# A change to a kernel

A Trainium2 kernel in raw Bass. Each change is traced through the code before it is run; then its result is given, and at the end why.

## The inputs

From the reference program:

~~~python
kernel_name = 'mk_decoder_preln_d2_seqx_r8_2bd516'
~~~

The reference program's inputs, by name, type and shape:

~~~text
x: float32 [16, 128, 128]
ctx_1024: float32 [16, 128, 128]
mask_Bx1xS2_if1: int32 [16, 1, 128]
mask_Bx1xSxS2_if1: int32 [16, 1, 128, 128]
L0_attn_w_ln_z: float32 [128, 128]
L0_attn_b_ln_z: float32 [128]
L0_attn_w_dt: float32 [128, 128]
L0_attn_b_dt: float32 [128]
L0_attn_w_y: float32 [128, 128]
L0_attn_b_y: float32 [128]
L0_attn_w_yact: float32 [128, 128]
L0_attn_b_yact: float32 [128]
L0_attn_h0: float32 [128]
L0_attn_w_fc: float32 [512, 128]
L0_attn_b_fc: float32 [512]
L0_attn_w_fcact: float32 [512, 128]
L0_attn_b_fcact: float32 [512]
L0_attn_w_out: float32 [128, 512]
L0_attn_b_out: float32 [128]
L0_attn_g_sio: float32 [128]
L0_attn_g_ffn: float32 [128]
L0_xattn_Wq: float32 [128, 128]
L0_xattn_bq: float32 [128]
L0_xattn_Wk: float32 [128, 128]
L0_xattn_bk: float32 [128]
L0_xattn_Wv: float32 [128, 128]
L0_xattn_bv: float32 [128]
L0_xattn_Wo: float32 [128, 128]
L0_xattn_bo: float32 [128]
L0_ffn_shared_gate: float32 [256, 128]
L0_ffn_shared_up: float32 [256, 128]
L0_ffn_shared_down: float32 [128, 256]
L0_ffn_gate_w: float32 [8, 128, 256]
L0_ffn_up_w: float32 [8, 128, 256]
L0_ffn_down_w: float32 [8, 256, 128]
L0_ffn_router_w: float32 [8, 128]
L0_ffn_routing_bias: float32 [8]
L1_attn_Wq: float32 [128, 128]
L1_attn_bq: float32 [128]
L1_attn_Wk: float32 [128, 128]
L1_attn_bk: float32 [128]
L1_attn_Wv: float32 [128, 128]
L1_attn_bv: float32 [128]
L1_attn_Wo: float32 [128, 128]
L1_attn_bo: float32 [128]
L1_xattn_Wv: float32 [128, 128]
L1_xattn_Wk: float32 [128, 128]
L1_xattn_Wq: float32 [128, 128]
L1_xattn_Wo: float32 [128, 128]
L1_xattn_bo: float32 [128]
L1_ffn_waff: float32 [8, 128]
L1_ffn_W1: float32 [8, 128, 512]
L1_ffn_b1: float32 [8, 512]
L1_ffn_W2: float32 [8, 512, 128]
L1_ffn_b2: float32 [8, 128]
L1_ffn_affinity_threshold: float32 []
~~~

## The kernel

This version passes the check below. Parts that the changes do not touch are left out, as marked.

~~~python
import concourse.bass as bass
from concourse import mybir
from contextlib import ExitStack, contextmanager
B, S, D, H = 16, 128, 128, 16
DH = D // H
NBLK = 4
GB = B // NBLK
BT = GB * S
NPAIR = NBLK // 2
NSTEP = 8
SB = B // NSTEP
ST = SB * S
# ... lines 13 to 24 left out
HB = B // 2
NT0 = (HB * S * TOPK + E0 * (S - 1)) // S
# ... lines 27 to 30 left out
STAGES = ["ctx", "sio", "ffn", "qp0", "ac0", "po0", "moe0", "qp1", "ac1", "po1", "qp2", "ac2", "po2",
# ... lines 32 to 49 left out
class Chain:
    def __init__(self, eng, sem, settled=None):
        self.eng, self.sem, self.base, self.k, self.settled = eng, sem, 0, 0, settled
    def settle(self):
        self.eng.sem_inc(self.settled, 1)
# ... lines 55 to 59 left out
    def __call__(self, ins, settle=False):
# ... lines 61 to 63 left out
        if settle:
            self.settle()
# ... lines 66 to 73 left out
def program(nc, t):
    f32, bf16, i32 = mybir.dt.float32, mybir.dt.bfloat16, mybir.dt.int32
    ALU, ACT, AX = mybir.AluOpType, mybir.ActivationFunctionType, mybir.AxisListType
    with ExitStack() as ctx:
# ... lines 78 to 85 left out
        x0_scr = [nc.dram_tensor("x0_scr%d" % h, (NT0 * S, D), f32, kind="Internal").ap() for h in range(2)]
# ... lines 87 to 105 left out
        halves = sb("halves", [128, 2, 4 * B])
        eps_tile = sb("eps_tile", [128, GB]); inv_d = sb("inv_d", [128, GB])
        keymask = sb("keymask", [B, S], bf16); one_row = sb("one_row", [H, ST], bf16)
        bn = sb("bn", [128, GB, 6]); mv_b = sb("mv_b", [128, GB, 2]); mv = sb("mv", [128, B, 2]); rstd = sb("rstd", [128, B])
        rr = sb("rr", [128, B]); r2 = sb("r2", [128, B]); ssq = sb("ssq", [128, B])
        ps_a = sb("ps_a", [128, GB]); ps_b = sb("ps_b", [128, GB])
        xn_tm = sb("xn_tm", [128, 2, GB, D]); nT = sb("nT", [128, 2, BT])
        wa = sb("wa", [128, 2, 2 * BT]); wb = sb("wb", [128, 2, 2 * BT])
        f = sb("f", [128, 6, BT])
        parts = sb("parts", [128, 2, NPART, BT], bf16)
        oT = sb("oT", [128, 2, BT])
        stack = sb("stack", [128, 4, H * ST], bf16)
        qflat = [stack[:, 0, :], stack[:, 1, :], wb[:, :, :].rearrange("p a n -> p (a n)").bitcast(bf16)]
        kflat = [stack[:, 2, :], stack[:, 3, :], f[:, 0:4, :].rearrange("p a n -> p (a n)").bitcast(bf16)]
        qst = [x.rearrange("p (h t) -> p h t", h=H) for x in qflat]
        kst = [x.rearrange("p (h t) -> p h t", h=H) for x in kflat]
        v0x = sb("v0x", [128, B, H, VC]); v2x = sb("v2x", [128, B, H, VC])
        vx = [v0x, v0x, v2x]
        attnT = y_tok
        negm = sb("negm", [128, H, SB]); mp = sb("mp", [128, 2, H, SB], bf16); mT = sb("mT", [64, S], bf16)
        rec = sb("rec", [128, H]); o_tok = sb("o_tok", [128, 2, H, DH])
        qn = sb("qn", [128, S]); top8 = sb("top8", [128, 8]); selT = sb("selT", [128, B, H])
        sel = sb("sel", [128, S])
        rl = sb("rl", [128, B, E0]); pr = sb("pr", [128, B, E0])
        pick = sb("pick", [128, 4, B * E0])
        junk = [pick[:, k, :] for k in range(4)]
        top_p = sb("top_p", [128, 2, B]); wts = sb("wts", [128, 2, B]); wsum = sb("wsum", [128, B])
        num = sb("num", [128, B, E1]); aff = sb("aff", [128, B, E1]); oh = sb("oh", [128, B, E1])
        a1 = sb("a1", [128, B, E1]); wn = sb("wn", [128, E1]); own = sb("own", [128, B]); mx = sb("mx", [128, B])
        xnorm = sb("xnorm", [128, B]); asum = sb("asum", [128, 1]); capv = sb("capv", [128, 1])
        negthr = sb("negthr", [128, 1]); rank = sb("rank", [128, B])
        affT = sel; ohT = sb("ohT", [128, S])
        b2s = qn
        step128 = sb("step128", [128, B])
        tile_no = sb("tile_no", [128, NT])
        out_row = sb("out_row", [128, B])
        rt = selT[:, :, :].rearrange("p b h -> p (b h)")
        tot_e, tiles_e, end_e, start_e, base_e = (rt[:, k * E1:(k + 1) * E1] for k in range(5))
        pos, pos_i = rt[:, 48:64], rt[:, 64:80].bitcast(i32)
        te = rt[:, 80:80 + NT + 6]
        pair, pair_i = rt[:, 112:112 + NT + 3], rt[:, 144:144 + NT + 3].bitcast(i32)
        tot_s, cum_s, excl_s, off_s = (f[:, 2, k * S:(k + 1) * S] for k in range(4))
        gb = rl[:, :, :].rearrange("p b e -> p (b e)")[:, 0:E1 * 4]
        hot = [pick[:, k, :].rearrange("p (b e) -> p b e", e=E0) for k in range(2)]
        cand = pick[:, 2, :].rearrange("p (b e) -> p b e", e=E0)
        disp0 = pick[:, 3, :]
        r0 = selT[:, :, :].rearrange("p b h -> p (b h)")
        tot_g, tiles_g, end_g, start_g, base_g = (r0[:, k * 2 * E0:(k + 1) * 2 * E0] for k in range(5))
        pos0, pos0_i = r0[:, 80:112], r0[:, 112:144].bitcast(i32)
        te0, te0_i = r0[:, 144:144 + 2 * NT0], r0[:, 192:192 + 2 * NT0].bitcast(i32)
        tot0, cum0, excl0, off0 = (f[:, 2, k * S:(k + 1) * S] for k in range(4))
        over0, ended0 = f[:, 3, 0:S], f[:, 3, S:S + 2 * NT0 * E0]
        room = stack[:, :, :].rearrange("p a n -> p (a n)").bitcast(f32)
        xs0 = room[:, 0:2 * NT0 * D].rearrange("p (t d) -> p t d", d=D)
        second = room[:, 2 * NT0 * D:(2 * NT0 + B) * D].rearrange("p (b d) -> p b d", d=D)
        late_nT = f[:, 0:2, :]
        low = stack[:, 0:2, :].rearrange("p a n -> p (a n)").bitcast(f32)
        high = stack[:, 2:4, :].rearrange("p a n -> p (a n)").bitcast(f32)
        b1_bc = low.rearrange("p (e n) -> p e n", e=E1)
        idle_e = high[:, 0:E1 * D].rearrange("p (e d) -> p e d", e=E1)
        xs = high[:, E1 * D:].rearrange("p (t d) -> p t d", t=NT)
        ys = f[:, :, :].rearrange("p k n -> p (k n)").rearrange("p (t d) -> p t d", t=NT)
        mask_i = wa[:, :, :].rearrange("p a n -> p (a n)").bitcast(i32).rearrange("p (b s) -> p b s", b=B)
        km_all = y_tok[:, :, :].rearrange("p b d -> p (b d)").bitcast(i32)
        km_i = wb[0:B, 0, 0:S].bitcast(i32)
        aff_rows = wa[:, :, :].rearrange("p a n -> p (a n)").rearrange("p (b s) -> p b s", b=B)
        v_batch = [f[:, 4, j * 256:j * 256 + (H - 1) * VC + 32] for j in range(2)]
        o_wide = f[:, 5, :]
        ps = ctx.enter_context(nc.psum_tensor("ps", [128, 8, 512], f32))
        T, U = ps[:, 0, :], ps[:, 1, :]
        A = [ps[:, 2, :], ps[:, 3, :]]
        Bk = [ps[:, 4:6, :], ps[:, 6:8, :]]
        BF = [b.rearrange("p a n -> p (a n)") for b in Bk]
        hT = Handoff(sem, "bankT", 1, dict(moe1=NT, ctx=4, sio=8, ffn=8, qp0=4, ac0=40, po0=4, moe0=4, qp1=8, ac1=40,
                                            po1=4, qp2=4, ac2=40, po2=4, aff=4, route=2))
        hU = Handoff(sem, "bankU", 1, dict(ctx=4, sio=4, ac0=16, moe0=2, qp1=2, ac1=16, ac2=16, aff=4, route=3))
        hA = Handoff(sem, "bankA", 2, dict(ctx=8, sio=4, ffn=4, ac0=64, moe0=4, qp1=4, ac1=64, ac2=64, moe1=NT))
        hB = Handoff(sem, "bankB", 2, dict(ctx=4, sio=4, ffn=16, qp0=4, ac0=32, po0=4, moe0=8, qp1=4, ac1=32,
                                           po1=4, qp2=4, ac2=32, po2=4, route=2))
        hXN = Handoff(sem, "xn_tm", 2, dict(ctx=4, sio=4, ffn=4, qp0=4, qp1=4, qp2=4, aff=4, moe1=NT))
        hNT = Handoff(sem, "nT", 2, dict(ctx=4, sio=4, ffn=4, qp0=4, moe0=2, qp1=4, qp2=4, aff=4, moe1=NT))
        hWA = Handoff(sem, "wa", 2, dict(sio=4, ffn=16, ac0=32, moe0=4, ac1=32, ac2=32, moe1=NT))
        hWB = Handoff(sem, "wb", 2, dict(sio=4, ffn=16, moe0=4, moe1=NT))
        hOT = Handoff(sem, "oT", 2, dict(sio=4, ffn=4, po0=4, po1=4, po2=4))
        half = dict(ctx=4, qp0=2, qp1=4, qp2=2)
        hP = [Handoff(sem, "parts%d" % s, 1, half, unit=P_UNIT) for s in range(2)]
        hO = Handoff(sem, "o_tok", 2, dict(ac0=16, ac1=16, ac2=16))
        hFV = [Handoff(sem, "to_split%d" % s, 1, half) for s in range(2)]
        hF45 = Handoff(sem, "f45", 2, dict(sio=4, qp1=4))
        hVB = Handoff(sem, "v_batch", 2, dict(ac0=16, ac1=16, ac2=16))
        hOW = Handoff(sem, "o_wide", 1, dict(ac0=16, ac1=16, ac2=16))
        hG = Handoff(sem, "gelu", 2, dict(moe1=NT))
# ... lines 198 to 203 left out
        dve_chain = sem("dve_chain"); pool_chain = sem("pool_chain"); act_chain = sem("act_chain")
        pool_settled = sem("pool_settled"); dve_settled = sem("dve_settled"); pe_settled = sem("pe_settled")
        stats_done = sem("stats_done"); rstd_done = sem("rstd_done")
# ... lines 207 to 220 left out
        rows_back = [sem("rows_back%d" % n) for n in range(NBLK)]; moe0_done = sem("moe0_done")
# ... lines 222 to 229 left out
        ys_raw = sem("ys_raw"); ys_ready = sem("ys_ready"); ys_stored = sem("ys_stored"); gathered = [sem("gathered%d" % k) for k in range(NBLK)]
        x_done = sem("x_done"); out_stored = sem("out_stored")
        def blk(tile, b, n=GB):
            return tile[:, bass.ts(b, n), :]
# ... lines 234 to 243 left out
        N0 = 2 * NT0
        PER = -(-NT0 // G0)
        def group(k):
            h, lo = k // PER, k % PER * G0
            return h, h * NT0 + lo, min(G0, NT0 - lo)
        def group_of(x):
            h, i = x // NT0, x % NT0
# ... lines 251 to 257 left out
        STAT = {s: 4 * k for k, s in enumerate(["sio", "qp0", "moe0", "qp1", "qp2", "aff"])}
# ... lines 259 to 268 left out
        def split(eng, link, stage, s, u, rope, keys=None):
            v, r, part = f[:, 2 * s, :], f[:, 2 * s + 1, :], parts[:, s]
            eng.wait_ge(hFV[s].filled, hFV[s].at(stage, u))
            link.settle()
            if rope:
                link(eng.tensor_tensor(v, v, r, ALU.add), settle=True)
            if keys is not None:
                link(eng.scalar_tensor_tensor(out=v, in0=keys, scalar=0.0, in1=v, op0=ALU.not_equal, op1=ALU.mult),
                     settle=True)
            eng.wait_ge(hP[s].freed, hP[s].free(stage, u))
            link.settle()
            link(eng.tensor_copy(part[:, 0, :], v), settle=True)
            link(eng.tensor_tensor(r, v, part[:, 0, :], ALU.subtract), settle=True)
            link(eng.tensor_copy(part[:, 1, :], r), settle=True)
            link.release(eng.tensor_tensor(part[:, 2, :], r, part[:, 1, :], ALU.subtract),
                         hP[s].filled, hP[s].at(stage, u), hFV[s].freed)
        block = ctx.enter_context(nc.Block())
        @block.sync
        def _(sp):
# ... lines 288 to 291 left out
            for b in range(NBLK):
# ... lines 293 to 327 left out
            def routed_transfers():
                for h in range(2):
                    sp.wait_ge(slots_scattered[h], 16 * HB * TOPK)
                    for k, (lo, hi) in enumerate(((0, G0), (G0, NT0))):
                        sp.dma_start(xs0[:, h * NT0 + lo:h * NT0 + hi, :],
                                     x0_scr[h][lo * S:hi * S].rearrange("(r p) d -> p r d", p=S))\
                          .then_inc(slots_loaded[h][k], 16)
                for k in range(2 * PER):
                    h, lo, n = group(k)
                    sp.wait_ge(slot_out, lo + n)
                    row = (lo - h * NT0) * S
                    sp.dma_start(x0_scr[h][row:row + n * S].rearrange("(r p) d -> p r d", p=S), xs0[:, lo:lo + n, :])\
                      .then_inc(slots_stored[h], 16)
            def attention_loads(a, queries, keys):
                stage, per = "qp%d" % a, len(queries) + len(keys)
                store_pair(stage, 0, queries, keys)
                if a == 1:
                    sp.wait_ge(moe0_done, 1)
# ... lines 346 to 358 left out
            for i in range(NPAIR):
# ... lines 360 to 378 left out
            for h in range(2):
                sp.dma_start(x0_scr[h].rearrange("(r p) d -> p r d", p=S),
                             sel[:, :].unsqueeze(1).broadcast_to([128, NT0, D])).then_inc(zero0_stored, 16)
            attention_loads(0, [q_scr[0]], [])
            routed_transfers()
            attention_loads(1, [q_scr[1]], [k_scr[1]])
            attention_loads(2, [q_scr[2]], [])
            sp.wait_ge(stack_freed, 3 * NSTEP + 3)
            sp.dma_start(low, t["b1"].rearrange("e n -> (e n)").partition_broadcast(128)).then_inc(b1_loaded, 16)
            sp.wait_ge(xs_scattered, 16 * B)
            for k, (lo, hi) in enumerate(((0, 4), (4, NT))):
                sp.dma_start(xs[:, lo:hi, :], xs_scr[lo * S:hi * S].rearrange("(r p) d -> p r d", p=S))\
                  .then_inc(xs_loaded[k], 16)
            with sp.Fori(0, NT // 2) as i:
                sp.wait_ge(ys_ready, i * 2 + 2)
                sp.dma_start(ys_scr[bass.ts(i, 2 * S)].rearrange("(r p) d -> p r d", p=S), ys[:, bass.ts(i, 2), :])\
                  .then_inc(ys_stored, 16)
            with sp.Fori(0, NBLK) as b:
                sp.wait_ge(x_done, b + 1)
                sp.dma_start(t["out"][bass.ts(b, GB)].rearrange("b t d -> t b d"), blk(x_tok, b)).then_inc(out_stored, 16)
            sp.wait_ge(out_stored, 16 * NBLK)
        @block.gpsimd
        def _(g):
            chain = Chain(g, pool_chain, pool_settled)
            def link(ins):
                chain(ins, settle=True)
            for r in rings:
                g.sem_inc(r.freed, r.depth * r.unit)
            g.sem_inc(stack_freed, 3)
            g.memset(ident[:, :], 0.0)
            g.memset(v0x[:, :, :, :], 1.0)
            g.memset(v2x[:, :, :, :], 1.0).then_inc(zero_ready, 1)
            g.wait_ge(zero_ready, 1)
            link(g.affine_select(out=ident[:, :], in_=ident[:, :], compare_op=ALU.not_equal, fill=1.0, base=0,
                                 pattern=[[-1, 128]], channel_multiplier=1))
            g.memset(halves[:, 0, :], -0.5)
            g.memset(halves[:, 1, :], 0.5)
            g.memset(eps_tile[:, :], LN_EPS)
            g.memset(inv_d[:, :], 1.0 / D)
            g.memset(one_row[:, :], 1.0).then_inc(one_rows, 1)
            g.memset(sel[:, :], 0.0).then_inc(zero_ready, 1)
            g.wait_ge(zero_ready, 2)
            g.wait_ge(w_loaded[0], W_LOADS[0])
# ... lines 422 to 434 stand in the diff
                        split(g, chain, stage, 1, i * per + p, rope)
            def attention(a):
                stage = "ac%d" % a
                g.wait_ge(hF45.freed, hF45.at(stage, 1))
                link(g.memset(f[:, 4:6, :], 0.0))
                g.wait_ge(v0_ready, NBLK if a == 0 else 2 * NBLK)
                g.wait_ge(v2_ready, NBLK)
                with chain.loop(NSTEP, 0) as n:
                    for j in range(2):
                        k = n * 2 + j
                        g.wait_ge(hVB.freed, hVB.at(stage, k))
                        chain.settle()
                        g.tensor_copy(v_batch[j][:, 0:H * VC],
                                      vx[a][:, bass.ds(k, 1), :, :].rearrange("p o h c -> p (o h c)"))\
                         .then_inc(hVB.filled, 1)
            with chain.loop(NBLK, 7) as b:
                q4 = bass.ts(b, GB)
                g.wait_ge(stats_done, b + 1)
                chain.settle()
                link(g.tensor_tensor(ps_a[:, :], mv[:, q4, 1], eps_tile[:, :], ALU.add))
                link(g.tensor_tensor(rstd[:, q4], ps_a[:, :], halves[:, 0, 0:GB], ALU.pow))
                link(g.tensor_tensor(ps_a[:, :], rstd[:, q4], rstd[:, q4], ALU.mult))
                link(g.tensor_tensor(ps_a[:, :], ps_a[:, :], mv[:, q4, 1], ALU.mult))
                link(g.tensor_scalar(ps_a[:, :], ps_a[:, :], RMS_EPS, None, ALU.add))
                link(g.tensor_tensor(ps_b[:, :], ps_a[:, :], halves[:, 0, 0:GB], ALU.pow))
                link(g.tensor_tensor(rr[:, q4], ps_b[:, :], rstd[:, q4], ALU.mult))
                g.sem_inc(rstd_done, 1)
            split_stage("ctx", 2)
            g.memset(ones[:, :], 1.0)
            g.memset(head_cols[:, :], 0.0)
            g.memset(batch_rows[:, :], 1.0)
            g.memset(earlier[:, :], 1.0)
            g.memset(causal[:, :], 0.0)
            g.iota(rev[:, :], [[-1, E1]], base=E1, channel_multiplier=0, allow_small_or_imprecise_dtypes=True)
            g.iota(step128[:, :], [[S, B]], base=0, channel_multiplier=0, allow_small_or_imprecise_dtypes=True)
            g.iota(tile_no[:, :], [[1, NT]], base=0, channel_multiplier=0, allow_small_or_imprecise_dtypes=True)
            g.iota(out_row[:, :], [[S, B]], base=NT * S, channel_multiplier=1, allow_small_or_imprecise_dtypes=True)
            link(g.tensor_copy(identb[:, :], ident[:, :]))
            link(g.affine_select(out=causal[:, :], in_=causal[:, :], compare_op=ALU.is_ge, fill=NEG, base=0,
                                 pattern=[[-1, 128]], channel_multiplier=1))
            link(g.affine_select(out=earlier[:, :], in_=earlier[:, :], compare_op=ALU.is_gt, fill=0.0, base=0,
                                 pattern=[[-1, 128]], channel_multiplier=1))
            link(g.affine_select(out=batch_rows[:, :], in_=batch_rows[:, :], compare_op=ALU.is_ge, fill=0.0, base=0,
                                 pattern=[[-E1, B]], channel_multiplier=1))
            link(g.affine_select(out=batch_rows[:, :], in_=batch_rows[:, :], compare_op=ALU.is_ge, fill=0.0,
                                 base=E1 - 1, pattern=[[E1, B]], channel_multiplier=-1))
            for d in range(DH):
                link(g.affine_select(out=head_cols[:, 7 * H:8 * H], in_=head_cols[:, 7 * H:8 * H],
                                     compare_op=ALU.not_equal, fill=1.0, base=-H * d, pattern=[[-1, H]],
                                     channel_multiplier=1))
            g.sem_inc(consts_ready, 1)
            with chain.loop(NBLK, 4) as b:
                q4 = bass.ts(b, GB)
                g.wait_ge(x1_done, b + 1)
                chain.settle()
                link(g.tensor_tensor(blk(x_tok, b), blk(x_tok, b), blk(y_tok, b), ALU.add))
                g.wait_ge(ssq_done, b * GB + GB)
                chain.settle()
                link(g.tensor_tensor(ps_b[:, :], ssq[:, q4], inv_d[:, :], ALU.mult))
                link(g.tensor_scalar(ps_a[:, :], ps_b[:, :], RMS_EPS, None, ALU.add))
                link(g.tensor_tensor(r2[:, q4], ps_a[:, :], halves[:, 0, 0:GB], ALU.pow))
                g.sem_inc(r2_done, 1)
            stats("qp0")
            split_stage("qp0", 1, True)
            attention(0)
            stats("moe0")
            g.wait_ge(zero0_stored, 32)
            g.wait_ge(pos0_ready, 1)
            for h in range(2):
                for b in range(h * HB, (h + 1) * HB):
                    for k in range(TOPK):
                        g.indirect_dma_start(x0_scr[h], bass.IndirectOffsetOnAxis(ap=pos0_i[:, k * B + b:k * B + b + 1], axis=0),
                                             y_tok[:, b, :], None).then_inc(slots_scattered[h], 16)
# ... lines 508 to 513 stand in the diff
                        g.indirect_dma_start(dst[:, b, :], None, x0_scr[h],
                                             bass.IndirectOffsetOnAxis(ap=pos0_i[:, k * B + b:k * B + b + 1], axis=0))\
# ... lines 516 to 523 stand in the diff
            attention(2)
            stats("aff")
            g.wait_ge(wn_raw, 1)
            g.tensor_tensor(wn[:, :], wn[:, :], halves[:, 1, 0:E1], ALU.pow).then_inc(wn_ready, 1)
            g.wait_ge(ssq_done, 2 * B)
            g.tensor_tensor(xnorm[:, :], ssq[:, :], halves[:, 1, 0:B], ALU.pow).then_inc(xnorm_ready, 1)
            g.wait_ge(pos_ready, 1)
            g.wait_ge(xhat_ready, NBLK)
            g.wait_ge(zero_stored, 32)
            for b in range(B):
                g.indirect_dma_start(xs_scr, bass.IndirectOffsetOnAxis(ap=pos_i[:, b:b + 1], axis=0), y_tok[:, b, :],
                                     None).then_inc(xs_scattered, 16)
            g.wait_ge(te_ready, 1)
            def tile_in(x, p):
                g.wait_ge(hXN.freed, hXN.at("moe1", x))
                chain.settle()
                g.tensor_copy(xn_tm[:, p, 0, :], tile_of(xs, x)).then_inc(hXN.filled, 1)
            def tile_out(x):
                _, e = experts_of(g, x + 3)
                g.wait_ge(ys_raw, x + 1)
                chain.settle()
                y = tile_of(ys, x)
                g.tensor_tensor(y, y, idle_e[:, bass.ds(e, 1), :].rearrange("p o d -> p (o d)"), ALU.subtract)\
                 .then_inc(ys_ready, 1)
            AHEAD = 6
            for x in range(AHEAD):
                if x % 4 == 0:
                    g.wait_ge(xs_loaded[x // 4], 16)
                tile_in(x, x % 2)
            with g.Fori(0, (NT - AHEAD) // 2) as i:
                for p in range(2):
                    tile_in(i * 2 + (AHEAD + p), p)
                    tile_out(i * 2 + p)
            for x in range(NT - AHEAD, NT):
                tile_out(x)
            g.wait_ge(ys_stored, 16 * (NT // 2))
            for b in range(B):
                g.indirect_dma_start(y_tok[:, b, :], None, ys_scr,
                                     bass.IndirectOffsetOnAxis(ap=pos_i[:, b:b + 1], axis=0))\
                 .then_inc(gathered[b // GB], 16)
        @block.scalar
        def _(act):
# ... lines 566 to 585 left out
            with link.loop(NPAIR, 0) as i:
                for p in range(2):
                    transposed("ctx", i, i * 2 + p, p)
                for p in range(2):
                    act.wait_ge(hA.filled, hA.at("ctx", i * 4 + 2 * p + 1))
                    link.release(act.activation(v2x[:, bass.ts(i * 2 + p, GB), :, 0:DH],
# ... lines 592 to 599 left out
            with link.loop(NPAIR, 0) as i:
# ... lines 601 to 622 left out
            with link.loop(NPAIR, 0) as i:
# ... lines 624 to 639 left out
            def query_stage(a):
                stage = "qp%d" % a
                with link.loop(NPAIR, 0) as i:
                    for p in range(2):
                        transposed(stage, i, i * (4 if a == 1 else 2) + p, p)
                    for p in range(2):
                        n = i * 2 + p
                        if a == 0:
                            continue
                        act.wait_ge(hB.filled, hB.at(stage, n))
                        if a == 1:
                            for q, bias in enumerate(("bq1", "bk1")):
                                act.wait_ge(hFV[q].freed, hFV[q].at(stage, n))
                                act.activation(f[:, 2 * q, :], Bk[p][:, q, :], ACT.Identity, bias=col[bias])\
                                   .then_inc(hFV[q].filled, 1)
                            act.wait_ge(hF45.freed, hF45.at(stage, n))
                            link.release(act.activation(f[:, 4 + p, :], Bk[p][:, 0, :], ACT.Abs, bias=col["bq1"]),
                                         hF45.filled, hF45.at(stage, n), hB.freed)
                        else:
                            act.sem_inc(hNT.freed, 1)
                            act.wait_ge(hFV[p].freed, hFV[p].at(stage, i))
                            link.release(act.activation(f[:, 2 * p, :], Bk[p][:, 0, :], ACT.Copy),
                                         hFV[p].filled, hFV[p].at(stage, i), hB.freed)
# ... lines 663 to 702 left out
            def output_stage(a):
                stage = "po%d" % a
                with link.loop(NPAIR, 0) as i:
# ... lines 706 to 711 left out
            query_stage(0)
# ... lines 713 to 718 left out
            for n in range(2, NBLK):
# ... lines 720 to 723 left out
            for n in range(NBLK):
# ... lines 725 to 734 left out
            act.wait_ge(hWA.freed, hWA.at("moe0", NBLK + 1))
# ... lines 736 to 747 left out
            query_stage(1)
            attention(1)
            output_stage(1)
            query_stage(2)
# ... lines 752 to 754 left out
            with link.loop(NPAIR, 0) as i:
                for p in range(2):
# ... lines 757 to 764 left out
                    act.activation(y_tok[:, bass.ts(i * 2 + p, GB), :], xn_tm[:, p], ACT.Copy).then_inc(xhat_ready, 1)
# ... lines 766 to 793 left out
        def _(v):
            link = Chain(v, dve_chain, dve_settled)
            def statistics(b):
                link.settle()
                for j in range(GB):
                    last = v.bn_stats(bn[:, j, :], x_tok[:, bass.ds(b * GB + j, 1), :].rearrange("p o d -> p (o d)"))
                link(last, settle=True)
                for j in range(GB):
                    last = v.bn_aggr(mv_b[:, j, :], bn[:, j, :])
                link(last)
                v.tensor_copy(mv[:, bass.ts(b, GB), :], mv_b[:, :, :]).then_inc(stats_done, 1)
            def normalise(stage, i, p, r=rstd, src=x_tok, sub=True):
                v.wait_ge(hXN.freed, hXN.at(stage, i * 2 + p))
                for j in range(GB):
                    tok = bass.ds(i * 8 + (4 * p + j), 1)
                    x_j = src[:, tok, :].rearrange("p o d -> p (o d)")
                    if sub:
                        last = v.tensor_scalar(xn_tm[:, p, j, :], x_j, mv[:, tok, 0], r[:, tok], ALU.subtract, ALU.mult)
# ... lines 812 to 814 left out
            def ln_wait(stage, i, p):
                v.wait_ge(rstd_done, i * 2 + (STAT[stage] + p + 1))
            v.wait_ge(x_loaded, 16 * NBLK)
            with link.loop(NBLK, 2) as b:
                statistics(b)
# ... lines 820 to 830 left out
            def values(stage, i, p, k, bias, ready):
                v.wait_ge(hA.filled, hA.at(stage, k))
                s = 0 if stage == "ctx" else p
                link.release(v.tensor_tensor(v0x[:, bass.ts(i * 2 + p, GB), :, 0:DH],
# ... lines 835 to 839 left out
            with link.loop(NPAIR, 2 * 5) as i:
                for p in range(2):
                    rope("ctx", i, p, 0, i * 2 + p, "bk0", "bk0s")
                    values("ctx", i, p, i * 4 + 2 * p, bv0, i * 2 + (p + 1))
                    split(v, link, "ctx", 0, i * 2 + p, True, keys=km_all[:, bass.ts(i * 2 + p, BT)])
# ... lines 845 to 848 left out
            with link.loop(NPAIR, 2) as i:
                for p in range(2):
                    ln_wait("sio", i, p)
                    for j in range(GB):
                        tok = bass.ds(i * 8 + (4 * p + j), 1)
                        v.tensor_scalar(y_tok[:, tok, :].rearrange("p o d -> p (o d)"),
                                        x_tok[:, tok, :].rearrange("p o d -> p (o d)"), mv[:, tok, 0], rstd[:, tok],
# ... lines 856 to 862 left out
                    v.wait_ge(hF45.freed, hF45.at("sio", n))
                    for j in range(GB):
                        c = slice(j * S, (j + 1) * S)
                        last = v.tensor_tensor_scan(f[:, 4 + p, c], wb[:, p, c], f[:, p, c], col["h0"],
                                                    ALU.mult, ALU.add)
                    link.release(last, hF45.filled, hF45.at("sio", n), hWA.freed)
                for p in range(2):
                    n = i * 2 + p
                    v.wait_ge(hU.filled, hU.at("sio", n))
                    v.sem_inc(hF45.freed, 1)
                    v.wait_ge(hOT.freed, hOT.at("sio", n))
                    link.release(v.scalar_tensor_tensor(out=oT[:, p, :], in0=U, scalar=col["b_y"], in1=wb[:, p, BT:],
                                                        op0=ALU.add, op1=ALU.mult),
                                 hOT.filled, hOT.at("sio", n), hU.freed, hWB.freed)
                for p in range(2):
                    n = i * 2 + p
                    v.wait_ge(hT.filled, hT.at("sio", i * 4 + (2 + p)))
                    v.sem_inc(hOT.freed, 1)
                    y_b = y_tok[:, bass.ts(n, GB), :].rearrange("p b d -> p (b d)")
                    link.release(v.tensor_tensor(y_b, y_b, T, ALU.add), x1_done, n + 1, hT.freed)
            def add_output(stage, n, k):
                v.wait_ge(hT.filled, hT.at(stage, k))
                v.sem_inc(hOT.freed, 1)
                x_b = x_tok[:, bass.ts(n, GB), :].rearrange("p b d -> p (b d)")
                link.release(v.tensor_tensor(x_b, x_b, T, ALU.add), hT.freed, hT.freed_at(stage, k))
                statistics(n)
            with link.loop(NPAIR, 4) as i:
                for p in range(2):
                    v.wait_ge(r2_done, i * 2 + (p + 1))
                    normalise("ffn", i, p, r=r2, src=y_tok, sub=False)
                for p in range(2):
                    for c in range(4):
                        k = 4 * p + c
                        v.wait_ge(hWA.filled, hWA.at("ffn", i * 8 + k))
                        v.wait_ge(hWB.freed, hWB.at("ffn", i * 8 + k))
                        link.release(v.scalar_tensor_tensor(out=wb[:, k % 2, 0:BT], in0=Bk[k % 2][:, 0, :],
                                                            scalar=col["b_fc%d" % c], in1=wa[:, k % 2, 0:BT],
                                                            op0=ALU.add, op1=ALU.mult),
                                     hWB.filled, hWB.at("ffn", i * 8 + k), hB.freed, hWA.freed)
# ... lines 902 to 909 stand in the diff
                    for p in range(2):
                        if a == 0:
                            rope(stage, i, p, p, i, "bq0", "bq0s")
                            v.sem_inc(hNT.freed, 1)
                            if p == 0:
                                split(v, link, stage, 0, i, True)
                        if a == 1:
                            values(stage, i, p, i * 2 + p, bv1, i * 2 + (NBLK + p + 1))
                            v.sem_inc(hNT.freed, 1)
                            split(v, link, stage, 0, i * 2 + p, False)
                        if a == 2 and p == 0:
                            split(v, link, stage, 0, i, False)
                    if a == 1:
                        v.wait_ge(hU.filled, hU.at(stage, i))
                        v.sem_inc(hF45.freed, 2)
                        v.wait_ge(zero_stored, 32)
                        link(v.tensor_copy(qn[:, :], U[:, 0:S]), settle=True)
                        v.sem_inc(hU.freed, 1)
                        for _ in range(NTOP // 8):
                            link(v.max(top8[:, :], qn[:, :]), settle=True)
                            link(v.match_replace(qn[:, :], top8[:, :], qn[:, :], -1.0), settle=True)
                        link(v.tensor_scalar(sel[:, :], qn[:, :], 0.0, None, ALU.is_lt))
                        v.sem_inc(sel_ready, 1)
                        v.wait_ge(hT.filled, hT.at(stage, i * 4 + 2))
                        link(v.tensor_copy(selT[:, bass.ts(i, 8), :].rearrange("p b h -> p (b h)"), T[:, 0:S]))
                        v.sem_inc(hT.freed, 1)
            def attention(a):
                stage = "ac%d" % a
                def maxima(n, u):
                    j, g4 = u // 4, u % 4
                    v.wait_ge(hA.filled, hA.at(stage, n * 8 + u))
                    v.tensor_reduce(negm[:, g4 * 4:g4 * 4 + 4, j], A[u % 2].rearrange("p (h k) -> p h k", h=4),
                                    AX.X, ALU.max, negate=True).then_inc(hA.freed, 1)
                def m_parts(n):
                    v.wait_ge(hA.freed, hA.freed_at(stage, n * 8 + 7))
                    link(v.tensor_copy(mp[:, 0], negm[:, :, :]))
                    v.tensor_tensor(mp[:, 1], negm[:, :, :], mp[:, 0], ALU.subtract).then_inc(mp_ready, 1)
                def m_store(n, k):
                    v.wait_ge(hT.filled, hT.at(stage, k))
# ... lines 949 to 986 left out
            def output_stage(a):
                stage = "po%d" % a
                with link.loop(NPAIR, 4) as i:
# ... lines 990 to 994 left out
            query_stage(0)
# ... lines 996 to 999 left out
            for n in range(NBLK):
                ln_wait("moe0", n // 2, n % 2)
                for j in range(GB):
                    tok = n * GB + j
                    last = v.tensor_scalar(y_tok[:, tok, :], x_tok[:, tok, :], mv[:, tok, 0:1], rstd[:, tok:tok + 1],
# ... lines 1005 to 1067 left out
            for k, src in enumerate((tot0, cum0)):
                last = v.tensor_reduce(pos0[:, k * B:(k + 1) * B].rearrange("p (h b) -> p h b", h=2), heb(src), AX.X, ALU.add)
            link(last)
            link(v.tensor_copy(pos0_i, pos0))
            v.sem_inc(pos0_ready, 1)
            hte = [128, NT0, E0]
            for h in range(2):
                last = v.tensor_tensor(ended0[:, h * NT0 * E0:(h + 1) * NT0 * E0].rearrange("p (t e) -> p t e", e=E0),
                                       tile_no[:, 0:NT0].unsqueeze(2).broadcast_to(hte),
                                       end_g[:, h * E0:(h + 1) * E0].unsqueeze(1).broadcast_to(hte), ALU.is_ge)
            link(last)
            link(v.tensor_reduce(te0, ended0.rearrange("p (t e) -> p t e", e=E0), AX.X, ALU.add))
            link(v.tensor_scalar(te0, te0, float(E0 - 1), None, ALU.min))
            link(v.tensor_copy(te0_i, te0))
            v.sem_inc(te0_ready, 1)
            shared_hidden(1)
            shared_add(0)
            shared_hidden(2)
            shared_add(1)
            shared_hidden(3)
            shared_add(2)
            shared_add(3)
            def combine(b):
                n = b // GB
                if b % GB == 0:
                    v.wait_ge(rows_back[n], 16 * GB * TOPK)
                for k, src in enumerate((y_tok, second)):
                    link(v.scalar_tensor_tensor(out=x_tok[:, b, :], in0=src[:, b, :], scalar=wts[:, k, b:b + 1],
                                                in1=x_tok[:, b, :], op0=ALU.mult, op1=ALU.add))
            for x in range(N0 + 1):
                if x < N0:
                    v.wait_ge(silu_done, x + 1)
                    v.tensor_tensor(wa[:, x % 2, BT:BT + I0], wa[:, x % 2, 0:I0], A[x % 2][:, I0:2 * I0], ALU.mult)\
                     .then_inc(prod_done, 1)
                if x >= 1:
                    y = x - 1
                    v.wait_ge(prod_T, y + 1)
                    if y >= 2:
                        v.wait_ge(down_done, y - 1)
# ... lines 1107 to 1119 stand in the diff
            attention(2)
            output_stage(2)
            for h in hFV:
                v.wait_ge(h.freed, h.at("aff", 0))
            v.wait_ge(route_pe, 1)
            link(v.tensor_copy(wn[:, :], U[:, 0:E1]))
            v.sem_inc(wn_raw, 1)
            with link.loop(NPAIR, 0) as i:
                for p in range(2):
                    ln_wait("aff", i, p)
                    normalise("aff", i, p)
                for p in range(2):
                    n = i * 2 + p
                    v.wait_ge(hU.filled, hU.at("aff", n))
                    v.sem_inc(hNT.freed, 1)
                    link.release(v.tensor_copy(num[:, bass.ts(n, GB), :].rearrange("p b e -> p (b e)"), U[:, 0:GB * E1]),
                                 num_ready, n + 1, hU.freed)
            v.wait_ge(wn_ready, 1)
            v.wait_ge(xnorm_ready, 1)
            be = [128, B, E1]
            link(v.tensor_tensor(a1[:, :, :], xnorm[:, :].unsqueeze(2).broadcast_to(be),
                                 wn[:, :].unsqueeze(1).broadcast_to(be), ALU.mult))
            link(v.tensor_scalar(a1[:, :, :], a1[:, :, :], 1e-9, None, ALU.add))
            link(v.reciprocal(a1[:, :, :], a1[:, :, :]))
            link(v.tensor_tensor(aff[:, :, :], num[:, :, :], a1[:, :, :], ALU.mult))
            v.tensor_reduce(asum[:, :], aff[:, :, :].rearrange("p b e -> p (b e)"), AX.X, ALU.add).then_inc(asum_ready, 1)
            link(v.tensor_reduce(own[:, :], aff[:, :, :], AX.X, ALU.max))
            own_b = own[:, :].unsqueeze(2).broadcast_to(be)
            link(v.tensor_tensor(oh[:, :, :], aff[:, :, :], own_b, ALU.is_equal))
            link(v.tensor_tensor(oh[:, :, :], oh[:, :, :], rev[:, :].unsqueeze(1).broadcast_to(be), ALU.mult))
            link(v.tensor_reduce(mx[:, :], oh[:, :, :], AX.X, ALU.max))
            link(v.tensor_tensor(oh[:, :, :], oh[:, :, :], mx[:, :].unsqueeze(2).broadcast_to(be), ALU.is_equal))
            v.sem_inc(aff_ready, 1)
            v.wait_ge(hT.filled, hT.at("route", 0))
            link(v.tensor_copy(affT[:, :], T[:, 0:S]))
            v.sem_inc(hT.freed, 1)
            v.wait_ge(hT.filled, hT.at("route", 1))
            link(v.tensor_copy(ohT[:, :], T[:, 0:S]))
# ... lines 1158 to 1164 left out
            for c in range(NBLK):
# ... lines 1166 to 1222 left out
            for n in range(NBLK):
# ... lines 1224 to 1242 left out
            for n in range(NBLK):
# ... lines 1244 to 1247 left out
        def _(pe):
# ... lines 1249 to 1269 left out
            with pe.Fori(0, NPAIR) as i:
# ... lines 1271 to 1285 left out
            with pe.Fori(0, NPAIR) as i:
# ... lines 1287 to 1305 left out
            with pe.Fori(0, NPAIR) as i:
# ... lines 1307 to 1327 left out
            def query_stage(a):
                stage = "qp%d" % a
                all_free(stage, hB)
                with pe.Fori(0, NPAIR) as i:
                    for p in range(2):
                        normalised(stage, i, i * (4 if a == 1 else 2) + p, p)
                    for p in range(2):
                        n = i * 2 + p
                        pe.wait_ge(hNT.filled, hNT.at(stage, n))
                        pe.wait_ge(hB.freed, hB.at(stage, n))
                        names = (("wq0", "wq0s"), ("wq1", "wk1"), ("wq2",))[a]
                        for q, name in enumerate(names):
                            last = mm(Bk[p][:, q, :], w[name][:, :], nT[:, p, :], start=True, stop=True)
                        last.then_inc(hB.filled, 1)
                        if a == 1:
                            pe.wait_ge(hA.freed, hA.at(stage, n))
                            tokens_out(A[p], p, w["wv1"][:, :], D, hA.filled)
                    if a == 1:
                        pe.wait_ge(hU.freed, hU.at(stage, i))
                        for b in range(8):
                            if b % 4 == 0:
                                pe.wait_ge(hF45.filled, hF45.at(stage, i * 2 + b // 4))
                            last = mm(U[:, 0:S], head_cols[:, (7 - b) * H:(15 - b) * H],
                                      f[:, 4 + b // 4, (b % 4) * S:(b % 4 + 1) * S], start=(b == 0), stop=(b == 7))
                        last.then_inc(hU.filled, 1)
                        pe.wait_ge(sel_ready, i + 1)
                        pe.wait_ge(hT.freed, hT.at(stage, i * 4 + 2))
                        tr(T[:, 0:S], sel[:, :], ident[:, :]).then_inc(hT.filled, 1)
                        pe.wait_ge(hT.freed, hT.at(stage, i * 4 + 3))
                        pe.sem_inc(hT.filled, 1)
                        pe.sem_inc(hT.freed, 1)
# ... lines 1359 to 1455 left out
            def output_stage(a):
                stage = "po%d" % a
                all_free(stage, hB)
                with pe.Fori(0, NPAIR) as i:
                    for p in range(2):
# ... lines 1461 to 1463 left out
                        mm(Bk[p][:, 0, :], w["wo%d" % a][:, :],
                           attnT[:, bass.ts(n, GB), :].rearrange("p b t -> p (b t)"), start=True, stop=True)\
# ... lines 1466 to 1470 left out
            query_stage(0)
# ... lines 1472 to 1478 left out
            def router(n):
# ... lines 1480 to 1489 left out
                if n == NBLK - 1:
# ... lines 1491 to 1533 left out
            pe.wait_ge(hT.freed, hT.at("moe0", NBLK))
            pe.wait_ge(hB.freed, hB.at("moe0", 2 * NBLK + 1))
            pe.wait_ge(hA.freed, hA.at("moe0", NBLK + 1))
            slots_in(0)
            chosen = {}
            for x in range(N0 + 2):
                if x < N0:
# ... lines 1541 to 1545 left out
                    chosen[x] = pe.value_load(te0_i[0:1, x:x + 1], min_val=0, max_val=E0 - 1)
# ... lines 1547 to 1567 left out
            query_stage(1)
            attention(1)
            output_stage(1)
            query_stage(2)
# ... lines 1572 to 1577 left out
            with pe.Fori(0, NPAIR) as i:
# ... lines 1579 to 1594 left out
            for c in range(NBLK):
# ... lines 1596 to 1665 left out
    a.update(wz=L0("w_ln_z").T, wdt=L0("w_dt").T, wya=L0("w_yact").T, wy=L0("w_y").T, wfc=L0("w_fc").T,
             wfa=L0("w_fcact").T, wout=L0("w_out").T.reshape(4, 128, D).transpose(1, 0, 2))
    X0, A1, X1 = (lambda n: z["L0_xattn_" + n]), (lambda n: z["L1_attn_" + n]), (lambda n: z["L1_xattn_" + n])
    a.update(wq0=X0("Wq")[:, feat], wq0s=X0("Wq")[:, partner], wk0=X0("Wk")[:, feat], wk0s=X0("Wk")[:, partner],
             wv0=X0("Wv"), wo0=X0("Wo"), wq1=A1("Wq")[:, feat], wk1=A1("Wk")[:, feat], wv1=A1("Wv"), wo1=A1("Wo"),
             wq2=X1("Wq").T[:, feat], wk2=X1("Wk").T[:, feat], wv2=X1("Wv").T, wo2=X1("Wo").T)
    M0, M1 = (lambda n: z["L0_ffn_" + n]), (lambda n: z["L1_ffn_" + n])
    a.update(gate=np.concatenate([M0("shared_gate").T[None], M0("gate_w")]).transpose(1, 0, 2),
             up=np.concatenate([M0("shared_up").T[None], M0("up_w")]).transpose(1, 0, 2),
             down=np.concatenate([M0("shared_down").T[None], M0("down_w")]).reshape(E0 + 1, 2, 128, D)
             .transpose(2, 0, 1, 3),
             router=M0("router_w").T, waff=M1("waff").T, b1=M1("b1"), w1=M1("W1").transpose(1, 0, 2),
             w2=M1("W2").reshape(E1, 4, 128, D).transpose(2, 0, 1, 3),
             b1c=M1("b1").reshape(E1, 4, 128).transpose(2, 0, 1), b2r=M1("b2"))
    a.update(bv0=X0("bv"), bv1=A1("bv"), rbias=M0("routing_bias"), thr=M1("affinity_threshold").reshape(1))
# ... lines 1681 to 1697 left out
~~~

## The check

Each version is built for the chip and then run in the instruction-level simulator with its race detector on. The run must end, and the outputs must be finite and agree with the reference within bounds. A version can fail by a data race, a semaphore race, a deadlock, NaN or inf, wrong values, a read of memory that it has not written, or a refusal by the build. The simulator fills memory that was never written with NaN and refuses most reads of bytes that still belong to an earlier tile. The race detector takes semaphore waits and drains, with what follows from them, as order. Queue order serves between TensorE's matmuls and transposes, except in the row-tile case below; on another engine it does not order a compute instruction's write after an earlier compute instruction's read, whatever the distance. It also counts as data races, when nothing orders them, two engines on one PSUM bank and 32-partition quadrant, reads included; two matmuls from different row tiles of one tiling mode into one bank and quadrant; and two Pool instructions in which different Q7 cores both read or both write the same 16 partitions, the cores being counted from each operand's start partition. A wait on an engine's compute instruction covers its earlier compute instructions. Most reads of SBUF or PSUM bytes last written under another tensor's name are refused, padding included.

## Change 1, to the kernel above

~~~diff
--- before.py
+++ after.py
@@ -422,13 +422,15 @@
             link(g.tensor_scalar(negbdt[:, :], col["b_dt"], -1.0, None, ALU.mult))
             link(g.tensor_scalar(negthr[:, :], thr[:, :], -1.0, None, ALU.mult))
             g.sem_inc(consts_ready, 1)
+            def block_stats(s, b):
+                g.wait_ge(stats_done, b + (STAT[s] + 1))
+                chain.settle()
+                link(g.tensor_tensor(ps_a[:, :], mv[:, bass.ts(b, GB), 1], eps_tile[:, :], ALU.add))
+                link(g.tensor_tensor(rstd[:, bass.ts(b, GB)], ps_a[:, :], halves[:, 0, 0:GB], ALU.pow))
+                g.sem_inc(rstd_done, 1)
             def stats(s):
                 with chain.loop(NBLK, 2) as b:
-                    g.wait_ge(stats_done, b + (STAT[s] + 1))
-                    chain.settle()
-                    link(g.tensor_tensor(ps_a[:, :], mv[:, bass.ts(b, GB), 1], eps_tile[:, :], ALU.add))
-                    link(g.tensor_tensor(rstd[:, bass.ts(b, GB)], ps_a[:, :], halves[:, 0, 0:GB], ALU.pow))
-                    g.sem_inc(rstd_done, 1)
+                    block_stats(s, b)
             def split_stage(stage, per, rope=False):
                 with chain.loop(NPAIR, per * (4 if rope else 3)) as i:
                     for p in range(per):
@@ -508,6 +510,9 @@
                     if h == 1:
                         g.wait_ge(slots_scattered[1], 16 * TOPK * (b - HB + 1))
             for h in range(2):
+                if h == 1:
+                    for n in range(2):
+                        block_stats("qp1", n)
                 g.wait_ge(slots_stored[h], 16 * PER)
                 for b in range(h * HB, (h + 1) * HB):
                     for k, dst in enumerate((y_tok, second)):
@@ -516,8 +521,12 @@
                          .then_inc(rows_back[b // GB], 16)
                     if h == 0:
                         g.wait_ge(rows_back[b // GB], 16 * TOPK * (b % GB + 1))
-            stats("qp1")
-            split_stage("qp1", 2)
+            for i in range(NPAIR):
+                if i == 1:
+                    for n in range(2, NBLK):
+                        block_stats("qp1", n)
+                for p in range(2):
+                    split(g, chain, "qp1", 1, i * 2 + p, False)
             attention(1)
             stats("qp2")
             split_stage("qp2", 1)
@@ -902,8 +911,10 @@
                 for p in range(2):
                     add_output("ffn", i * 2 + p, i * 4 + (2 + p))
             def query_stage(a):
-                stage = "qp%d" % a
                 with link.loop(NPAIR, (4, 2 * 3 + SELECT_LINKS, 3)[a]) as i:
+                    query_pair(a, i)
+            def query_pair(a, i):
+                    stage = "qp%d" % a
                     for p in range(2):
                         ln_wait(stage, i, p)
                         normalise(stage, i, p)
@@ -1107,13 +1118,18 @@
                     v.tensor_copy(wb[:, y % 2, 0:I0], Bk[y % 2][:, 0, 0:I0]).then_inc(hid_done, 1)
                 if 0 <= x - (N0 - HB) < HB:
                     combine(x - (N0 - HB))
-            for n in range(NBLK):
-                if n >= 2:
+            for n in range(2):
+                statistics(n)
+            def second_half():
+                for n in range(2, NBLK):
                     for b in range(n * GB, (n + 1) * GB):
                         combine(b)
-                statistics(n)
-            v.sem_inc(moe0_done, 1)
-            query_stage(1)
+                    statistics(n)
+                v.sem_inc(moe0_done, 1)
+            for i in range(NPAIR):
+                query_pair(1, i)
+                if i == 0:
+                    second_half()
             attention(1)
             output_stage(1)
             query_stage(2)
~~~

### Trace

1. The diff, hunk by hunk.
   - Pool: the body of `stats` becomes `block_stats(s, b)` (ps_a, mv, rstd, rstd_done).
   - Pool gathers: at `h == 1`, `block_stats("qp1", 0)` and `(…, 1)` now run before `slots_stored[1]`.
   - Pool: `stats("qp1")` and `split_stage("qp1", 2)` become an unrolled loop. Blocks 2 and 3 get their statistics at `i == 1`.
   - Vector: the body of `query_stage` becomes `query_pair(a, i)`.
   - Vector tail: statistics(0) and (1), then `query_pair(1, 0)`, then `second_half()` (combine 8..15, statistics 2 and 3, moe0_done), then `query_pair(1, 1)`.

2. `block_stats`: does its arithmetic change? For qp1, STAT is 12, so the waits are stats_done 13, 14, 15, 16, as before. It makes two links per block and `chain.loop(NBLK, 2)` still declares two. The outputs are rstd columns 0:4, 4:8 and so on, and rstd_done rises one per block. Vector's `ln_wait` asks for 13 and 14 for pair 0, then 15 and 16 for pair 1. The numbers match.

3. The early statistics on Pool: can they deadlock?
   - Pool waits for stats_done 14, which Vector raises after its x loop.
   - In that loop the last trips x = N0-8..N0-1 run combine(0..7). These need `rows_back[0]` and `rows_back[1]`, and those gathers belong to h = 0, already issued and waited for by Pool.
   - Trip x = N0 gives 8, which is not below HB, so no second-half combine runs there.
   - Nothing printed in the expert loop needs a gather of h = 1, so the wait ends.
   - `slots_stored[1]` is raised by SP from slot_out, independent of Pool's h = 1 gathers in the printed lines.

4. The Pool qp1 loop: u = i*2+p runs 0, 1, 2, 3, as `i * per + p` did. The split has three links, and the chain now counts them directly. For i = 1, Pool waits for stats_done 15 and 16, so Vector must finish pair 0 and `second_half`. Pair 0 on Vector needs only splits u = 0 and below from Pool, as step 6 shows. `second_half` needs `rows_back[2]` and `[3]`, issued before u = 0. No cycle appears.

5. SP and moe0_done: SP does `store_pair(stage, 0, …)` and then waits moe0_done. Pair 0's parts are therefore stored before that wait, and the two splits of each slot can drain. moe0_done still follows combine(15), so loads into `stack`, which holds `second`, stay behind its last read. The lines of SP that raise `zero_stored`, awaited inside pair 0, are left out and cannot be placed.

6. Now the bytes that pair 0 writes while the h = 1 gathers may be in flight. Vector ends pair 0 with `link(v.tensor_copy(selT[:, bass.ts(i, 8), :]…, T[:, 0:S]))`. With H = 16 and i = 0 this is columns 0..127 of selT. The alias `r0` is selT, and `pos0_i` is `r0[:, 112:144]`.
   - The h = 1 gathers use `pos0_i[:, k * B + b]` for b = 8..15: columns 120..127 for k = 0 and 136..143 for k = 1.
   - Columns 120..127 are therefore overwritten by pair 0, before `second_half` waits `rows_back[2]` or `[3]`.
   - In the version before, combine(8..15) waited both counts at 16*GB*TOPK first, so every gather was complete before selT was written. That order is gone.

7. Does something else order the index reads before the write?
   - Scalar at n = 1 waits `hFV[1].freed`. With a depth of one this needs Pool's split u = 0.
   - Only then does it fill f[:, 5] and hF45. TensorE's matmuls for b = 4..7 need that fill, then hU, sel_ready and hT follow, and then the selT copy.
   - So the copy follows completion of a Pool arithmetic instruction queued behind the gathers.
   - That covers earlier Pool engine instructions. A gather is a DMA, and the Trainium skill on DMA says the order an author has is the full completion semaphore. Pool waits for `rows_back` only under `if h == 0`, so the h = 1 counts are awaited by nobody before pair 0's copy.
   - The same skill says the Pool cores compute the descriptors, so the physical index fetch may well be over. If the detector charges the offset operand to the Pool instruction, the chain covers it; if to the DMA, the two accesses are unordered.

8. The other destinations of those gathers: y_tok[8..15] and `second`. Pair 0 reads x_tok tokens 0..7 and writes xn_tm, v0x, f, parts, qn, sel and selT. It touches neither destination. `wts`, which combine reads later, is separate from all of these.

9. Other aliases under selT: te0_i starts at column 192, beyond pair 0's range, and TensorE loads it in its expert loop, which precedes `query_stage(1)` on that queue. The tot_g group and pos0 are consumed on Vector before pos0_ready. These close. Pair 1 writes columns 128..255, covering 136..143, but only after `second_half` has waited `rows_back[2]` and `[3]`.

10. `query_pair` with a plain integer i: the addresses become `bass.ds(0, 1)`, `bass.ts(0, 8)` and the like. statistics(n) already used integers in this place. Links inside the loop for a = 0 and a = 2 stay in `link.loop`. The unrolled a = 1 links advance the counter directly.

11. x_tok and mv across the split: combine(8..15) writes tokens 8..15 and pair 0 normalises tokens 0..7, so no bytes meet. statistics(2) and (3) write mv blocks 2 and 3, while Pool has read only blocks 0 and 1 for qp1. Pool's rstd for those blocks waits stats_done. Bank use by TensorE and Scalar keeps its order.

12. Weighing: counts and deadlock checks come out clean where printed. The one exposed place is selT columns 120..127: the offsets of eight in-flight indirect DMAs, rewritten without any wait on their completion. Stale indices are unlikely in practice, because the descriptors precede split u = 0, so wrong values are a lesser risk. The forecast is a data race on `pos0_i`, with substantial doubt as to whether the offset read counts with the Pool instruction.

Verdict before the run: it fails with a data race (chance of passing: 42 in 100).

### Result

The version failed with a data race.

~~~text
RaceCondition: Single-core race (core 0)
WRITE(selT) without proper synchronization with prior op READ(selT) that updates rows_back2 to 16, but this WRITE only waited on rows_back2 >= 0.
Prior Instruction I-1211 :  PL DMACopy out=[dt.float32@y_tok_set+1024:[[2048, 128], [1, 128]]] in=[dt.float32@x0_scr1_set:[[128, 2944], [1, 128]], dt.int32@selT_set+120:[[256, 128], [1, 1]], R[Pool_last_index_1209]] queue=qPoolDynamic mode=Copy oob_is_err=True cce_op=AluOpType.bypass single_packet=False ant_dge_precooked=False  update:S[rows_back2]+=16
Current Instruction I-6231 : DVE TensorCopy wait:S[bankT_filled]>=75 out=[dt.float32@selT_set:[[256, 128], [1, 128]]] in=[dt.float32@ps_set:[[4096, 128], [1, 128]]]  update:S[dve_chain]++1
~~~

## Trying a fix

Step 6 names this fault, and the run settles step 7's doubt: the gather I-1211 (`rows_back2`, `selT_set+120`) owns its offset read, while copy I-6231 waits for none of `rows_back2`. The copy needs the full counts of `rows_back[2]` and `rows_back[3]` first; waiting there keeps pair 0's earlier work overlapped.

~~~diff
--- before.py
+++ after.py
@@ -943,4 +943,6 @@
                         v.sem_inc(sel_ready, 1)
                         v.wait_ge(hT.filled, hT.at(stage, i * 4 + 2))
+                        for n in range(2, NBLK):
+                            v.wait_ge(rows_back[n], 16 * GB * TOPK)
                         link(v.tensor_copy(selT[:, bass.ts(i, 8), :].rearrange("p b h -> p (b h)"), T[:, 0:S]))
                         v.sem_inc(hT.freed, 1)
~~~

Each of the two semaphores receives GB * TOPK gathers of 16, so the wait asks for its final count and covers every offset read in columns 120..127. Pool issues those gathers before split u = 0, and `slots_stored[1]` needs no printed result of pair 0, so no cycle appears. Pair 1 and `combine` meet counts already reached. The remaining risk is a second race in `second_half` or pair 1, hidden so far by the early stop. Chance of passing: 83 in 100.

The patched version passed the check.

The run confirms that waiting for both full counts removes the reported race and that the check finds no second fault behind it; the patched version was not run on a chip. It cures the fault. It gives up the overlap of the h = 1 gathers with pair 0's selT copy and with the `v.sem_inc(hT.freed, 1)` after it. Extending Pool's `if h == 0` wait to h = 1 was another place, but it would hold Pool's qp1 splits too.

## Why change 1 failed

The rule comes from the message: the check counts an indirect DMA's offset read as lasting until its semaphore rises, and a later Pool arithmetic instruction does not stand in for it. The Trainium skill on DMA likewise names the completion semaphore as the order. Before the change, `combine` supplied that wait ahead of `query_stage(1)`.

Chip: unclear. The copy follows Pool's split u = 0, queued behind the gathers, and Q7 cores compute descriptors, but the run does not settle when a chip reads the offsets.

The trace in hindsight. Step 6 decided the case, and its columns recount as 112 + 8 through 112 + 15.

Step 9 is false in saying that the tot_g group is consumed on Vector before pos0_ready: `end_g` is read for `ended0` after `v.sem_inc(pos0_ready, 1)`, and before te0_ready. It is still ahead of pair 0, so nothing follows from it. Step 4's "as step 6 shows" is a wrong reference: step 6 says nothing of splits, and the chain through split u = 0 is in step 7. Step 8's list of what pair 0 writes leaves out `top8`, which is not a destination of those gathers either. Step 12 states as a fact that the descriptors precede split u = 0, where step 7 only called the index fetch probably over.

The doubt in step 7 is settled for the checker alone: it charges the offset read to the DMA, despite the chain through split u = 0. That says nothing about the chip.

Step 5 leaves `zero_stored` open because its lines are left out, and what it says of `store_pair` leans on left-out lines too. Step 10's chain counting and step 11's "Bank use by TensorE and Scalar keeps its order" lean on left-out lines; the patched version passed with both unchanged.

To carry over. When work is moved ahead of a wait on indirect DMAs, check every alias of the tile holding their offsets, not just the destinations. Compare the moved write's columns with the offset columns of indirect DMAs whose full semaphore count has not yet been awaited.
